# A change to a kernel

A Trainium2 kernel in Tile for eight cores. Each change is traced through the code before it is run; then its result is given, and at the end why.

## The inputs

From the reference program:

~~~python
kernel_name = 'mk_adj_preln_d4_adj_r2_753952'
~~~

The reference program's inputs, by name, type and shape, before any split over the cores:

~~~text
x: bfloat16 [1354, 256]
adj: bfloat16 [1354, 1354]
L0_gnn_Wq: bfloat16 [256, 256]
L0_gnn_bq: bfloat16 [256]
L0_gnn_Wk: bfloat16 [256, 256]
L0_gnn_bk: bfloat16 [256]
L0_gnn_Wv: bfloat16 [256, 256]
L0_gnn_bv: bfloat16 [256]
L1_gnn_W_sa: bfloat16 [256, 256]
L1_gnn_a_sa: bfloat16 [1, 512]
L1_gnn_W_gcnb: bfloat16 [256, 256]
L1_gnn_b_gcnb: bfloat16 [256]
L1_gnn_Wa: bfloat16 [1, 512]
L1_gnn_ba: bfloat16 [1]
L1_gnn_Wb: bfloat16 [1, 512]
L1_gnn_bb: bfloat16 [1]
L2_gnn_W: bfloat16 [256, 256]
L2_gnn_b: bfloat16 [256]
L3_gnn_W: bfloat16 [256, 256]
L3_gnn_U: bfloat16 [256, 256]
~~~

## The kernel

This version passes the check below. Parts that the changes do not touch are left out, as marked.

~~~python
import numpy as np
import ml_dtypes
import concourse.bass as bass
from concourse import mybir
BF = mybir.dt.bfloat16
F32 = mybir.dt.float32
AF = mybir.ActivationFunctionType
OP = mybir.AluOpType
AX = mybir.AxisListType
N, D, NC = 1354, 256, 8
Q = 170
NT = (96, 74)
WT = (96, 80)
NCH = (6, 5)
C0 = (0, 6)
C = 11
BIG = 1.0e30
VW = 258
BANKS = ((0, 3), (3, 3), (6, 3), (9, 2))
TBANKS = (((0, 5), (5, 5), (10, 1)), ((0, 6), (6, 5)))
ALL = [list(range(NC))]
def input_shard_spec():
    return {}
# ... lines 24 to 37 left out
def kernel(tc, ins, outs):
    with tc.manual_schedule():
        _body(tc, ins, outs)
def _body(tc, ins, outs):
# ... lines 42 to 50 left out
    def within(v, lo, hi):
        return nc.s_assert_within(v, lo, hi, skip_runtime_bounds_check_because=why)
# ... lines 53 to 55 left out
    with tc.sbuf_pool(name="sb", bufs=1) as sb, tc.psum_pool(name="ps", bufs=1) as ps:
        def S(shape, dt, name):
            return sb.tile(shape, dt, name=name)
        def bank(name, dt=F32):
            return ps.tile([128, 512 if dt == F32 else 1024], dt, name=name, tag="st", bufs=5)
        def small(name, dt=F32):
            return ps.tile([128, 512 if dt == F32 else 1024], dt, name=name, tag="sm", bufs=3)
# ... lines 63 to 66 left out
        W = {}
        def wtile(nm):
            W[nm] = S([128, 2, D], BF, nm + "_s")
        def loadw(nm, eng):
            if nm not in W:
                wtile(nm)
            eng.dma_start(out=W[nm][:], in_=ins[nm][:, :].rearrange("(k p) f -> p k f", p=128))
        def loadr(nm, n, eng):
            W[nm] = S([1, n], BF, nm + "_s")
            src = ins[nm]
            src = src[:].unsqueeze(0) if len(src.shape) == 1 else src[:, :]
            eng.dma_start(out=W[nm][:], in_=src)
# ... lines 79 to 85 left out
        act.activation(warm_act[:, 0:1], warm_src[0:1, 0:1], AF.Exp)
        def warm(n, cols=512):
            w = small("warm")
            for _ in range(n):
                pe.matmul(w[:, 0:cols], warm_src[:, 0:128], warm_src[:, 0:cols], start=True, stop=True)
        loadw("L0_gnn_Wv", act)
        ident = S([128, 128], BF, "ident")
        onesb = S([128, 176], BF, "onesb")
# ... lines 94 to 119 left out
        ht = {i: S([128, 2, 176], BF, f"ht{i}") for i in (0, 1, 3)}
        gh = [[S([128, NCH[t], VW if i in (0, 3) else D], BF, f"gh{i}{t}") for t in range(2)] for i in range(4)]
        vn = {i: S([96, 2, D], BF, f"vn{i}") for i in (0, 3)}
        gt0 = [S([128, 2, NC, WT[t]], BF, f"gta{t}") for t in range(2)]
        gt3 = [S([128, 2, NC, WT[t]], BF, f"gtd{t}") for t in range(2)]
# ... lines 125 to 141 left out
        with tc.collective(replica_groups=ALL, sems=16, shared_outs=shared) as cc:
            sem = list(cc.sems)
            nsem = [0]
            def send(dst, src, pattern, acquire, **sizes):
                s = sem[nsem[0]]
                nsem[0] += 1
                kw = {"sizes": sizes} if sizes else {}
                inc = cc.remote_dma_broadcast_einops(dst, src, remote_sem=s, repeat=pattern, **kw)
                return (s, inc, acquire)
            def send_all(calls):
                s = sem[nsem[0]]
                total, acquires = 0, []
                for f in calls:
                    i0 = nsem[0]
                    _, inc, acq = f()
                    nsem[0] = i0
                    total += inc
                    acquires += acq
                nsem[0] += 1
                return [(s, total, acquires)]
            def arrive(*tokens):
                for s, inc, acquire in tokens:
                    cc.wait_inc(s, inc, acquire=acquire)
            def send_rows(g, h, t):
                w = WT[t]
                return send(g[t][:, :, 0:D], h[0:w, t, :], "R (a c) f -> S (R a) c f", [g[t][:, :, 0:D]], a=16, c=NCH[t])
            def send_t(g, h, t):
                return send(g[t][:], h[:, :, t * 96:t * 96 + WT[t]], "R p k f -> S p k R f", [g[t][:]])
            def key_t(g, k, c):
                t = 0 if c < 6 else 1
                return g[t][:, k].rearrange("p r f -> p (r f)")[:, c - C0[t]::NCH[t]]
            def key_n(g, c):
                t = 0 if c < 6 else 1
                return g[t][:, c - C0[t]]
            def layernorm(i, src, pre, post, mid=None):
                st, mv, ve, rs, xc = [], [], [], [], []
                for t in range(2):
                    st.append(S([96, 6], F32, f"st{i}{t}"))
                    mv.append(S([96, 2], F32, f"mv{i}{t}"))
                    ve.append(S([96, 1], F32, f"ve{i}{t}"))
                    rs.append(S([96, 1], F32, f"rs{i}{t}"))
                    xc.append(S([96, D], F32, f"xc{i}{t}"))
                def stats(t):
                    dve.bn_stats(st[t][0:NT[t]], src[0:NT[t], t, :])
                def rstd(t):
                    n = NT[t]
                    dve.bn_aggr(mv[t][0:n], st[t][0:n])
                    dve.tensor_scalar(ve[t][0:n], mv[t][0:n, 1:2], 1e-5, None, OP.add)
                    pool.tensor_tensor(rs[t][0:n], ve[t][0:n], mhalf[0:n, 0:1], OP.pow)
                def center(t):
                    n = NT[t]
                    dve.tensor_scalar(xc[t][0:n], src[0:n, t, :], mv[t][0:n, 0:1], 0.0, OP.subtract, OP.max)
                pre(0)
                stats(0)
                rstd(0)
                center(0)
                pre(1)
                stats(1)
                act.mul(hn[i][0:96, 0, :], xc[0][:], rs[0][:])
                send0 = post(0)
                rstd(1)
                if send0:
                    send0()
                center(1)
                if mid:
                    mid(xc)
                dve.tensor_scalar(hn[i][0:74, 1, :], xc[1][0:74], rs[1][0:74], None, OP.mult)
                send1 = post(1)
                if send1:
                    send1()
                return xc, rs
            def transpose_own(i, t, eng):
                n = NT[t]
                pt = small(f"pt{i}{t}", BF)
                v = pt[:, 0:192].rearrange("p (k f) -> p k f", k=2)
                for k in range(2):
                    pe.transpose(v[:, k, 0:n], hn[i][0:n, t, k * 128:k * 128 + 128], ident[0:n, 0:n])
                dst = ht[i][:, :, t * 96:t * 96 + n]
                if eng is act:
                    act.copy(dst, v[:, :, 0:n])
                else:
                    dve.tensor_copy(dst, v[:, :, 0:n])
            def col_of(row_ap, n, p, off):
                for j in range(n):
                    pe.matmul(p[:, off + j:off + j + 1], row_ap[:, j * 128:(j + 1) * 128], onesb[0:1, 0:1],
                              start=True, stop=True, skip_group_check=True)
            def transpose_w(w, dst, tag):
                p = small(tag, BF)
                v = p[:, 0:512].rearrange("p (k f) -> p k f", k=2)
                for dk in range(2):
                    for ek in range(2):
                        pe.transpose(v[:, dk, ek * 128:ek * 128 + 128], w[:, ek, dk * 128:dk * 128 + 128], ident[:])
                act.copy(dst[:], v)
            def matw(lw, rw, dst, scale, tag):
                p = bank(tag)
                v = p[:].rearrange("p (k f) -> p k f", k=2)
                for dk in range(2):
                    for ek in range(2):
                        pe.matmul(v[:, dk, :], lw[:, ek, dk * 128:dk * 128 + 128], rw[:, ek, :],
                                  start=(dk == 0 and ek == 0), stop=(dk == 1 and ek == 1), skip_group_check=True)
                act.mul(dst[:], v, scale)
            def queries(m, hT, t, tag, eng, bias=None):
                n = NT[t]
                p = small(f"{tag}p{t}")
                v = p[:, 0:2 * n].rearrange("p (k f) -> p k f", k=2)
                g = S([128, 2, n], BF, f"{tag}{t}")
                for mk in range(2):
                    for k in range(2):
                        pe.matmul(v[:, mk, :], m[:, k, mk * 128:mk * 128 + 128], hT[:, k, t * 96:t * 96 + n],
                                  start=(mk == 0 and k == 0), stop=(k == 1), skip_group_check=True)
                if bias is None:
                    (act.copy if eng is act else dve.tensor_copy)(g[:], v)
                else:
                    for mk in range(2):
                        if eng is act:
                            act.activation(g[:, mk, :], v[:, mk, :], AF.Identity, bias=bias[:, mk:mk + 1])
                        else:
                            dve.tensor_scalar(g[:, mk, :], v[:, mk, :], bias[:, mk:mk + 1], None, OP.add)
                return g
            def values(i, w, t, eng):
                n = NT[t]
                p = small(f"vp{i}{t}")
                for k in range(2):
                    pe.matmul(p[0:n, 0:D], ht[i][:, k, t * 96:t * 96 + n], w[:, k, :], start=(k == 0), stop=(k == 1))
                (act.copy if eng is act else dve.tensor_copy)(vn[i][0:n, t, :], p[0:n, 0:D])
            Wq, Wk = W["L0_gnn_Wq"], W["L0_gnn_Wk"]
            m0 = S([128, 2, D], BF, "m0")
            matw(Wq, Wk, m0, 1.0 / 16.0, "m0p")
            wvT = S([128, 2, D], BF, "wvT")
            c0 = S([128, 2], F32, "c0")
            e_t0, e_h1, e_h2, e_t3 = [], [], [], []
            adjt = S([128, C, Q], BF, "adjt")
            def adj_blocks(t):
                n = NT[t]
                v = adjn[0:n, t, :].rearrange("p (r f) -> p r f", r=NC)
                dve.tensor_copy(adjb[0][0:n, t], v[:, :, 0:96])
                dve.tensor_copy(adjb[1][0:n, t, :, 0:74], v[:, :, 96:Q])
            adjp = [bank(f"adjp{b}", BF) for b in range(4)]
            def adj_tr(b, t):
                c_, nch = BANKS[b]
                n = NT[t]
                for j in range(nch):
                    kt = 0 if c_ + j < 6 else 1
                    src = adjb[kt][0:n, t].rearrange("p r f -> p (r f)")[:, c_ + j - C0[kt]::NCH[kt]]
                    pe.transpose(adjp[b][:, j * Q + t * 96:j * Q + t * 96 + n], src, ident[0:n, 0:n])
            def adj_evac(b, eng):
                c_, nch = BANKS[b]
                d = adjt[:, c_:c_ + nch, :]
                s = adjp[b][:, 0:nch * Q].rearrange("p (c f) -> p c f", f=Q)
                (act.copy if eng is act else dve.tensor_copy)(d, s)
            c0p = small("c0p")
            def post0(t):
                transpose_own(0, t, act)
                if t == 0:
                    warm(1)
                else:
                    adj_tr(2, 0)
                    adj_tr(3, 0)
                return lambda: e_t0.append(send_t(gt0, ht[0], t))
            def mid0(xc):
                adj_blocks(0)
                adj_tr(0, 0)
                adj_tr(1, 0)
                warm(1, 256)
            transpose_w(W["L0_gnn_Wv"], wvT, "wvp")
            warm(2)
            for m in range(2):
                for k in range(2):
                    pe.matmul(c0p[:, m:m + 1], Wk[:, k, m * 128:m * 128 + 128], bqc[:, k:k + 1],
                              start=(m == 0 and k == 0), stop=(m == 1 and k == 1), skip_group_check=True)
            layernorm(0, xt, lambda t: None, post0, mid0)
            adj_blocks(1)
            act.mul(c0[:], c0p[:, 0:2], 1.0 / 16.0)
            adj_tr(0, 1)
            adj_tr(1, 1)
            adj_evac(0, dve)
            adj_evac(1, act)
            g0 = [queries(m0, ht[0], 0, "g0", dve, c0)]
            adj_tr(2, 1)
            adj_tr(3, 1)
            adj_evac(2, dve)
            g0.append(queries(m0, ht[0], 1, "g0", act, c0))
            adj_evac(3, act)
            values(0, wvT, 0, dve)
            values(0, wvT, 1, act)
            e_h0 = send_all([lambda t=t: send_rows(gh[0], vn[0], t) for t in range(2)])
            late = ("L1_gnn_W_gcnb", "L2_gnn_W", "L3_gnn_W", "L3_gnn_U")
            for nm in late:
                wtile(nm)
                pool.memset(W[nm][:, 0, 0:1], 0.0)
            adjc = S([128, 11, 176], BF, "adjc")
            pool.memset(adjc[:, :, 0:6], 0.0)
            pool.memset(adjc[:, :, 170:176], 1.0)
            pool.memset(adjc[:, 10, :], 0.0)
            diagt = S([128, C, Q], BF, "diagt")
            pool.memset(diagt[:, 0, 0:1], 0.0)
            pool.memset(wcol[:, :, 0:1], 0.0)
            for j, nm in enumerate(("L1_gnn_a_sa", "L1_gnn_Wa", "L1_gnn_Wb")):
                sp.dma_start(out=wcol[:, j, :], in_=ins[nm][:, :].rearrange("o (j p) -> p (o j)", p=128))
            loadw("L1_gnn_W_gcnb", sp)
            loadr("L1_gnn_b_gcnb", D, sp)
            loadr("L2_gnn_b", D, sp)
            sp.dma_start(out=diagt[:], in_=diag_d[:, :, :])
# ... lines 345 to 350 left out
            for nm in late[1:]:
                loadw(nm, sp)
            for h in (hn[1], hn[2], vn[3]):
                pool.memset(h[64:96, 1, :], 0.0)
            pool.memset(yn[64:96, 1, :], 0.0)
            pool.memset(ht[3][:, :, Q:176], 0.0)
            pool.memset(vn1[64:96, 1, :], 0.0)
            pool.memset(vn1[:, :, D + 1:VW], 0.0)
            pool.memset(srn[:], 0.0)
            def view(tile, t, nch):
                return tile[:, 0:nch * NT[t]].rearrange("p (c f) -> p c f", f=NT[t])
            def open_bank(tag, t, b, lhs, rhs, pads=False):
                c_, nch = TBANKS[t][b]
                n = NT[t]
                st = bank(f"{tag}{t}{b}")
                v = view(st, t, nch)
                pads = pads and c_ + nch > 6
                if pads:
                    pe.matmul(v, ident[:], padc[:, c_:c_ + nch].unsqueeze(2).to_broadcast([128, nch, n]),
                              start=True, stop=False, skip_group_check=True)
                pe.matmul(v, lhs[:], rhs[:, c_:c_ + nch, t * 96:t * 96 + n], start=not pads, stop=False, skip_group_check=True)
                return v
            def softmax(i, s, g, gt, between=None, idle=()):
                pm = [S([128, 3, NT[t]], BF, f"pm{i}{t}") for t in range(2)]
                nm = [S([NT[t], 1], BF, f"nm{i}{t}") for t in range(2)]
                et = [S([128, C, NT[t]], BF, f"et{i}{t}") for t in range(2)]
                def dots(t, b, j0=0):
                    c_, nch = TBANKS[t][b]
                    for j in range(j0, nch):
                        for k in range(2):
                            pe.matmul(s[t][b][:, j, :], key_t(gt, k, c_ + j), g[t][:, k, :],
                                      start=False, stop=(j == nch - 1 and k == 1), skip_group_check=True)
                def top(t, b):
                    dve.tensor_reduce(pm[t][:, b, :], s[t][b].rearrange("p c f -> p f c"), AX.X, OP.max)
                def flip(t):
                    p = small(f"mt{i}{t}", BF)
                    for b in range(2):
                        pe.transpose(p[0:NT[t], b * 128:b * 128 + 128], pm[t][:, b, :], ident[:])
                    return p
                def neg(t, p):
                    dve.tensor_reduce(nm[t][:], p[0:NT[t], 0:256], AX.X, OP.max, negate=True)
                def sub(t):
                    n = NT[t]
                    for b, (c_, nch) in enumerate(TBANKS[t]):
                        pe.matmul(s[t][b], nm[t][:].to_broadcast([n, 128]),
                                  ident[0:n, 0:n].unsqueeze(1).to_broadcast([n, nch, n]),
                                  start=False, stop=True, skip_group_check=True)
                    for b, (c_, nch) in enumerate(TBANKS[t]):
                        act.activation(et[t][:, c_:c_ + nch, :], s[t][b], AF.Exp)
                idle = list(idle) + [None] * 4
                run = lambda f: f() if f else None
                dots(0, 0)
                top(0, 0)
                if between:
                    between()
                else:
                    dots(1, 0)
                    top(1, 0)
                dots(0, 2)
                dve.tensor_tensor(pm[0][:, 0, :], s[0][2][:, 0, :], pm[0][:, 0, :], OP.max)
                dots(0, 1)
                top(0, 1)
                if between:
                    dots(1, 0)
                    top(1, 0)
                dots(1, 1)
                run(idle[0])
                p0 = flip(0)
                if not between:
                    top(1, 1)
                neg(0, p0)
                if between:
                    top(1, 1)
                run(idle[1])
                sub(0)
                p1 = flip(1)
                neg(1, p1)
                run(idle[2])
                sub(1)
                return et
            def rowsum(tag, et, t):
                p = small(tag)
                for c in range(C):
                    pe.matmul(p[0:NT[t], 0:1], et[:, c, :], onesb[:, 0:1], start=(c == 0), stop=(c == C - 1), skip_group_check=True)
                return p
            def gather(p, g, w, chunks, n, q0=0):
                v = p[:, 0:2 * n].rearrange("p (k f) -> p k f", k=2)
                for c in chunks:
                    for k in range(2):
                        pe.matmul(v[:, k, :], key_n(g, c)[:, k * 128:k * 128 + 128], w[:, c, q0:q0 + n],
                                  start=(c == 0 and k == 0), stop=(c == C - 1), skip_group_check=True)
                return v
            def evac(v, n, name, eng):
                u = S([128, 2, n], BF, name)
                (act.copy if eng is act else dve.tensor_copy)(u[:], v)
                return u
            def attend(p, et, g, t, width):
                n = NT[t]
                for c in range(C):
                    pe.matmul(p[0:n, 0:width], et[t][:, c, :], key_n(g, c)[:, 0:width],
                              start=(c == 0), stop=(c == C - 1), skip_group_check=True)
            def attend_t(tag, p, et, g, den, eng):
                n = NT[1]
                v = gather(small(f"{tag}p"), g, et[1], range(C), n)
                dp = rowsum(f"{tag}d", den[1], 1)
                u = evac(v, n, tag, eng)
                for k in range(2):
                    pe.matmul(p[0:n, k * 128:k * 128 + 128], u[:, k, :], ident[:], start=(k == 0), stop=(k == 1), skip_group_check=True)
                return dp[0:n, 0:1]
            def project(p, u, w, t, start=True):
                n = NT[t]
                for k in range(2):
                    pe.matmul(p[0:n, 0:D], u[:, k, :], w[:, k, :], start=(start and k == 0), stop=(k == 1), skip_group_check=True)
            bvp = small("bvp")
            pe.matmul(bvp[0:96, 0:D], onesb[0:1, 0:96], W["L0_gnn_bv"][:, :], start=True, stop=True)
            xb = S([96, 2, D], F32, "xb")
            s0 = [[None] * 3, [None] * 2]
            s0[0][0] = open_bank("s0", 0, 0, ident2, adjt, True)
            def between0():
                s0[0][2] = open_bank("s0", 0, 2, ident2, adjt, True)
                s0[0][1] = open_bank("s0", 0, 1, ident2, adjt, True)
                s0[1][0] = open_bank("s0", 1, 0, ident2, adjt, True)
                s0[1][1] = open_bank("s0", 1, 1, ident2, adjt, True)
            wsT = S([128, 2, D], BF, "wsT")
            whl = S([128, 2, 2], BF, "whl")
            wrb = S([96, D], F32, "wrb")
            wlr_p = []
            def weights1a():
                transpose_w(W["L1_gnn_W_sa"], wsT, "wsp")
            def weights1b():
                p = small("wlrp")
                for k in range(2):
                    pe.matmul(p[0:96, 0:D], wcol[:, 0, 2 + k:3 + k].to_broadcast([128, 96]), wsT[:, k, :],
                              start=(k == 0), stop=(k == 1), skip_group_check=True)
                for m in range(2):
                    for k in range(2):
                        pe.matmul(p[:, D + m:D + m + 1], wsT[:, k, m * 128:m * 128 + 128], wcol[:, 0, k:k + 1],
                                  start=(k == 0), stop=(k == 1), skip_group_check=True)
                wlr_p.append(p)
            arrive(*e_t0)
            for t in range(2):
                dve.tensor_tensor(xb[0:NT[t], t, :], bvp[0:NT[t], 0:D], xt[0:NT[t], t, :], OP.add)
            et0 = softmax(0, s0, g0, gt0, between0,
                          [weights1a, lambda: warm(1, 256), lambda: (weights1b(), warm(1, 256))])
            dve.tensor_scalar(whl[:, 0, :], wlr_p[0][:, D:D + 2], 0.99, None, OP.mult)
            dve.tensor_scalar(wrb[:], wlr_p[0][0:96, 0:D], -0.99, None, OP.mult)
            dve.scalar_tensor_tensor(whl[:, 1, :], wlr_p[0][:, D:D + 2], 0.99, whl[:, 0, :], OP.mult, OP.subtract)
            m1 = S([128, C, Q], BF, "m1")
            dve.tensor_scalar(m1[:], adjt[:], 0.0, BIG, OP.is_equal, OP.mult)
            at = S([128, C, Q], BF, "at")
            dve.tensor_scalar(at[:], adjt[:], 0.0, None, OP.not_equal)
            gb_r = S([1, 2], BF, "gb_r")
            wg = S([128, 4, 2], BF, "wg")
            arrive(*e_h0)
            x1 = S([96, 2, D], F32, "x1")
            rd0 = S([96, 2], F32, "rd0")
            o0 = [bank("o00"), bank("o01")]
            attend(o0[0], et0, gh[0], 0, D + 1)
            den0 = [o0[0][0:96, D:D + 1], attend_t("u01", o0[1], et0, gh[0], et0, act)]
            act.copy(gb_r[:, 0:1], W["L1_gnn_ba"][:])
            act.copy(gb_r[:, 1:2], W["L1_gnn_bb"][:])
            act.copy(wg[:], wcol[:, 1:3, :].rearrange("p w j -> p j w"))
            def pre1(t):
                n = NT[t]
                dve.reciprocal(rd0[0:n, t:t + 1], den0[t])
                dve.scalar_tensor_tensor(x1[0:n, t, :], o0[t][0:n, 0:D], rd0[0:n, t:t + 1], xb[0:n, t, :], OP.mult, OP.add)
            def post1(t):
                e_h1.append(send_rows(gh[1], hn[1], t))
                transpose_own(1, t, act)
                slope(t)
                if t == 0:
                    warm(1)
            slb = bank("slb")
            def slope(t):
                n = NT[t]
                for hl in range(2):
                    for k in range(2):
                        pe.matmul(slb[:, t * 96:t * 96 + n], whl[:, hl, k:k + 1].to_broadcast([128, 128]), ht[1][:, k, t * 96:t * 96 + n],
                                  start=(hl == 0 and k == 0), stop=(hl == 1 and k == 1), skip_group_check=True)
            dot_s = S([96, D], F32, "dot_s")
            def dot_r(t, x):
                n = NT[t]
                dve.scalar_tensor_tensor(dot_s[0:n, :], x[0:n], 1.0, wrb[0:n, :], OP.mult, OP.mult, accum_out=dr[0:n, t:t + 1])
            cnt_p = small("cntp")
            for c in range(C):
                pe.matmul(cnt_p[0:1, 0:Q], onesb[:, 0:1], at[:, c, :], start=(c == 0), stop=(c == C - 1), skip_group_check=True)
            cnt = S([1, 2, 176], F32, "cnt")
            pool.memset(cnt[:], 1.0)
            b2f = S([1, D], F32, "b2f")
            pool.tensor_copy(b2f[:], W["L2_gnn_b"][:])
            warm(4)
            xc1, rs1 = layernorm(1, x1, pre1, post1, lambda xc: dot_r(1, xc[1]))
            dot_r(0, xc1[0])
            for t in (1, 0):
                n = NT[t]
                dve.tensor_tensor(srn[0:n, t:t + 1], dr[0:n, t:t + 1], rs1[t][0:n], OP.mult)
            e_s = send_all([lambda t=t: send(gsr[t][:], srn[0:WT[t], t:t + 1], "R (a c) f -> S (R a) c f", [gsr[t][:]], a=16, c=NCH[t])
                            for t in range(2)])
            act.activation(er[:], srn[:], AF.Exp, scale=1.0 / 99.0)
            pool.tensor_copy(vn1[:, :, D], er[:])
            for t in range(2):
                n = NT[t]
                p = small(f"vp1{t}")
                for k in range(2):
                    pe.matmul(p[0:n, 0:D], ht[1][:, k, t * 96:t * 96 + n], W["L1_gnn_W_sa"][:, k, :], start=(k == 0), stop=(k == 1))
                act.mul(vn1[0:n, t, 0:D], p[0:n, 0:D], er[0:n, t:t + 1])
            e_v1 = [send(gv1[t][:], vn1[0:WT[t], t, :], "R (a c) f -> S (R a) c f", [gv1[t][:]], a=16, c=NCH[t]) for t in range(2)]
            act.copy(cnt[0:1, 0, 0:Q], cnt_p[0:1, 0:Q])
            ac = S([128, 11, 176], BF, "ac")
            dve.tensor_scalar(ac[:], adjc[:], 0.0, None, OP.not_equal)
            s3 = S([128, C, Q], BF, "s3")
            def s3_bank(b):
                c_, nch = BANKS[b]
                dve.scalar_tensor_tensor(s3[:, c_:c_ + nch, :], diagt[:, c_:c_ + nch, :], pid16[:, 0:1],
                                         adjt[:, c_:c_ + nch, :], OP.is_equal, OP.add)
            s3_bank(0)
            x1h = S([96, 2, D], F32, "x1h")
            for t in range(2):
                n = NT[t]
                pool.tensor_scalar(x1h[0:n, t, :], x1[0:n, t, :], 0.5, None, OP.add)
            tt_p = bank("ttp")
            arrive(e_h1[0])
            gather(tt_p, gh[1], adjt, range(0, 6), Q)
            arrive(e_h1[1])
            ttv = gather(tt_p, gh[1], adjt, range(6, C), Q)
            tt = evac(ttv, Q, "tts", act)
            gate_p = small("gatep")
            for t in range(2):
                n = NT[t]
                o = gate_p[0:n, t * 4:t * 4 + 2]
                for k in range(2):
                    pe.matmul(gate_p[0:n, t * 4 + 2:t * 4 + 3], ht[1][:, k, t * 96:t * 96 + n], whl[:, 0, k:k + 1],
                              start=(t == 0 and k == 0), stop=(k == 1), skip_group_check=True)
                pe.matmul(o, onesb[0:1, 0:n], gb_r[:], start=False, stop=False, skip_group_check=True)
                for k in range(2):
                    pe.matmul(o, ht[1][:, k, t * 96:t * 96 + n], wg[:, 2 + k, :], start=False, stop=False, skip_group_check=True)
                for k in range(2):
                    pe.matmul(o, tt[:, k, t * 96:t * 96 + n], wg[:, k, :], start=False, stop=(k == 1), skip_group_check=True)
            pb = small("pb")
            first = True
            for t in range(2):
                n = NT[t]
                pe.matmul(pb[0:n, t * D:t * D + D], onesb[0:1, 0:n], W["L1_gnn_b_gcnb"][:, :], start=first, stop=False, skip_group_check=True)
                first = False
                for k in range(2):
                    pe.matmul(pb[0:n, t * D:t * D + D], tt[:, k, t * 96:t * 96 + n], W["L1_gnn_W_gcnb"][:, k, :],
                              start=False, stop=(k == 1), skip_group_check=True)
            wk = S([128, C, Q], F32, "wk")
            et1 = S([128, C, Q], BF, "et1")
            gth = S([96, 4], F32, "gth")
            el = S([96, 2], F32, "el")
            def span(x, t, b):
                c_, nch = TBANKS[t][b]
                return x[t][:, c_:c_ + nch, :]
            arrive(*e_s)
            pa = [bank("pa0"), bank("pa1")]
            def attend1(chunks):
                for c in chunks:
                    for t in range(2):
                        n = NT[t]
                        pe.matmul(pa[t][0:n, 0:D + 1], et1[:, c, t * 96:t * 96 + n], key_n(gv1, c)[:, 0:D + 1],
                                  start=(c == 0), stop=(c == C - 1), skip_group_check=True)
            for b, (c_, nch) in enumerate(BANKS):
                for c in range(c_, c_ + nch):
                    kt = 0 if c < 6 else 1
                    dve.scalar_tensor_tensor(wk[:, c, :], slb[:, 0:Q], gsr[kt][:, c - C0[kt], :], m1[:, c, :], OP.subtract, OP.max)
                act.activation(et1[:, c_:c_ + nch, :], wk[:, c_:c_ + nch, :], AF.Exp, scale=-1.0)
                if b == 1:
                    for t in range(2):
                        n = NT[t]
                        act.activation(gth[0:n, 2 * t:2 * t + 2], gate_p[0:n, 4 * t:4 * t + 2], AF.Tanh, scale=0.5)
                        act.activation(el[0:n, t:t + 1], gate_p[0:n, 4 * t + 2:4 * t + 3], AF.Exp, scale=1.0 / 99.0)
            for t in range(2):
                n = NT[t]
                dve.tensor_scalar(gth[0:n, 2 * t:2 * t + 2], gth[0:n, 2 * t:2 * t + 2], 0.5, 0.5, OP.mult, OP.add)
            yb = S([96, 2, D], F32, "yb")
            y1 = S([96, 2, D], F32, "y1")
            th = [S([96, D], F32, f"th{t}") for t in range(2)]
            x2 = S([96, 2, D], F32, "x2")
            ca = S([96, 2], F32, "ca")
            def y_b(t):
                n = NT[t]
                dve.tensor_scalar(yb[0:n, t, :], pb[0:n, t * D:t * D + D], gth[0:n, 2 * t + 1:2 * t + 2], None, OP.mult)
            def scale_a(pa):
                for t in range(2):
                    n = NT[t]
                    dve.scalar_tensor_tensor(ca[0:n, t:t + 1], el[0:n, t:t + 1], 1e-5, pa[t][0:n, D:D + 1], OP.mult, OP.add)
                for t in range(2):
                    dve.reciprocal(ca[0:NT[t], t:t + 1], ca[0:NT[t], t:t + 1])
                for t in range(2):
                    n = NT[t]
                    dve.tensor_tensor(ca[0:n, t:t + 1], ca[0:n, t:t + 1], gth[0:n, 2 * t:2 * t + 1], OP.mult)
            def y_a(t, pa):
                n = NT[t]
                dve.scalar_tensor_tensor(y1[0:n, t, :], pa[0:n, 0:D], ca[0:n, t:t + 1], yb[0:n, t, :], OP.mult, OP.add)
                act.activation(th[t][0:n, :], y1[0:n, t, :], AF.Tanh, scale=0.5)
            arrive(e_v1[0])
            attend1(range(0, 6))
            arrive(e_v1[1])
            attend1(range(6, C))
            for t in range(2):
                y_b(t)
            scale_a(pa)
            for t in range(2):
                y_a(t, pa[t])
            def pre2(t):
                n = NT[t]
                dve.scalar_tensor_tensor(x2[0:n, t, :], th[t][0:n, :], 0.5, x1h[0:n, t, :], OP.mult, OP.add)
            def post2(t):
                e_h2.append(send_rows(gh[2], hn[2], t))
            deg_p = bank("degp")
            for c in range(11):
                pe.matmul(deg_p[0:1, 0:Q], onesb[:, 0:1], ac[:, c, 6:176], start=(c == 0), stop=(c == 10), skip_group_check=True)
            act.copy(cnt[0:1, 1, 0:Q], deg_p[0:1, 0:Q])
            w3T = S([128, 2, D], BF, "w3T")
            transpose_w(W["L3_gnn_W"], w3T, "w3p")
            warm(2)
            deg4 = small("deg4")
            for t in range(2):
                n = NT[t]
                pe.matmul(deg4[0:n, t:t + 1], cnt[0:1, 1, t * 96:t * 96 + n], onesf[:], start=True, stop=True, skip_group_check=True)
            warm(2)
            layernorm(2, x2, pre2, post2)
            rdeg = S([96, 2], F32, "rdeg")
# ... lines 675 to 678 left out
            nb3 = S([128, C, Q], BF, "nb3")
            dve.tensor_scalar(nb3[:], s3[:], 0.0, -BIG, OP.is_le, OP.mult)
            t1T = S([128, 2, D], BF, "t1T")
            matw(W["L3_gnn_U"], w3T, t1T, 1.0, "t1p")
            o2 = [bank("o20"), bank("o21")]
            for t in range(2):
                pe.matmul(o2[t][0:NT[t], 0:D], cnt[0:1, 0, t * 96:t * 96 + NT[t]], b2f[:], start=True, stop=False, skip_group_check=True)
            m3 = S([128, 2, D], BF, "m3")
            matw(t1T, w3T, m3, 1.0, "m3p")
            u2p = [small("u2p0"), small("u2p1")]
            arrive(e_h2[0])
            for t in range(2):
                gather(u2p[t], gh[2], at, range(0, 6), NT[t], t * 96)
            arrive(e_h2[1])
            u2v = [gather(u2p[t], gh[2], at, range(6, C), NT[t], t * 96) for t in range(2)]
            u2 = [evac(u2v[0], 96, "u20", act), evac(u2v[1], 74, "u21", dve)]
            for t in range(2):
                project(o2[t], u2[t], W["L2_gnn_W"], t, False)
            x3 = S([96, 2, D], F32, "x3")
            def pre3(t):
                n = NT[t]
                dve.scalar_tensor_tensor(x3[0:n, t, :], o2[t][0:n, 0:D], rdeg[0:n, t:t + 1], x2[0:n, t, :], OP.mult, OP.add)
            g3 = []
            def post3(t):
                transpose_own(3, t, act)
                if t == 0:
                    s3b[1].append(open_bank("s3", 1, 1, ident, nb3))
                    warm(1, 256)
                g3.append(queries(m3, ht[3], t, "g3", act if t == 0 else dve))
                if t == 0:
                    warm(1)
                return lambda: e_t3.append(send_t(gt3, ht[3], t))
            s3b = [[open_bank("s3", 0, b, ident, nb3) for b in range(3)], [open_bank("s3", 1, 0, ident, nb3)]]
            warm(4)
            layernorm(3, x3, pre3, post3)
            values(3, W["L3_gnn_W"], 0, act)
            values(3, W["L3_gnn_W"], 1, act)
            e_h3 = send_all([lambda t=t: send_rows(gh[3], vn[3], t) for t in range(2)])
            arrive(*e_t3)
            et3 = softmax(3, s3b, g3, gt3, None, [lambda: warm(2, 256), None, lambda: warm(2, 256)])
            es3 = [S([128, C, NT[t]], BF, f"es3{t}") for t in range(2)]
            for t in range(2):
                for b, (c_, nch) in enumerate(TBANKS[t]):
                    dve.tensor_tensor(span(es3, t, b), span(et3, t, b), s3[:, c_:c_ + nch, t * 96:t * 96 + NT[t]], OP.mult)
            arrive(*e_h3)
            rd3 = S([96, 2], F32, "rd3")
            o3 = [bank("o30"), bank("o31")]
            den30 = rowsum("den30", et3[0], 0)
            attend(o3[0], es3, gh[3], 0, D)
            den3 = [den30[0:96, 0:1], attend_t("u31", o3[1], es3, gh[3], et3, act)]
            e_y = []
            for t in range(2):
                n = NT[t]
                dve.reciprocal(rd3[0:n, t:t + 1], den3[t])
                dve.scalar_tensor_tensor(yn[0:n, t, :], o3[t][0:n, 0:D], rd3[0:n, t:t + 1], x3[0:n, t, :], OP.mult, OP.add)
                e_y.append(send(go[t][:], yn[0:n, t, :], "R p f -> S p R f", [go[t][:]]))
            lo, hi = 0, 96
            for t in range(2):
                arrive(e_y[t])
                sp.dma_start(out=out[0:1190, :].rearrange("(r l) f -> l r f", l=Q)[lo:hi], in_=go[t][:, 0:7, :])
                last = 96 if t == 0 else 68
# ... lines 740 to 742 left out
~~~

## The check

Each version is built for the chip and then run in the instruction-level simulator with its race detector on. The run must end, and the outputs must be finite and agree with the reference within bounds. A version can fail by a data race, a semaphore race, a deadlock, NaN or inf, wrong values, a read of memory that it has not written, or a refusal by the build. The simulator fills memory that was never written with NaN and refuses most reads of bytes that still belong to an earlier tile. Tile gives a tile its slot at its first write; tiles of one tag take their slots in the order in which the code first writes them, while other ready work may be reordered; a deadlock over slots is found when the kernel is built.

## Change 1, to the kernel above

~~~diff
--- before.py
+++ after.py
@@ -322,9 +322,6 @@
             adj_evac(2, dve)
             g0.append(queries(m0, ht[0], 1, "g0", act, c0))
             adj_evac(3, act)
-            values(0, wvT, 0, dve)
-            values(0, wvT, 1, act)
-            e_h0 = send_all([lambda t=t: send_rows(gh[0], vn[0], t) for t in range(2)])
             late = ("L1_gnn_W_gcnb", "L2_gnn_W", "L3_gnn_W", "L3_gnn_U")
             for nm in late:
                 wtile(nm)
@@ -370,7 +367,7 @@
                               start=True, stop=False, skip_group_check=True)
                 pe.matmul(v, lhs[:], rhs[:, c_:c_ + nch, t * 96:t * 96 + n], start=not pads, stop=False, skip_group_check=True)
                 return v
-            def softmax(i, s, g, gt, between=None, idle=()):
+            def softmax(i, s, g, gt_e, between=None, idle=()):
                 pm = [S([128, 3, NT[t]], BF, f"pm{i}{t}") for t in range(2)]
                 nm = [S([NT[t], 1], BF, f"nm{i}{t}") for t in range(2)]
                 et = [S([128, C, NT[t]], BF, f"et{i}{t}") for t in range(2)]
@@ -397,20 +394,25 @@
                                   start=False, stop=True, skip_group_check=True)
                     for b, (c_, nch) in enumerate(TBANKS[t]):
                         act.activation(et[t][:, c_:c_ + nch, :], s[t][b], AF.Exp)
+                gt, e_t = gt_e
                 idle = list(idle) + [None] * 4
                 run = lambda f: f() if f else None
+                arrive(e_t[0])
                 dots(0, 0)
                 top(0, 0)
                 if between:
-                    between()
+                    between[2]()
+                    between[0]()
                 else:
                     dots(1, 0)
                     top(1, 0)
+                arrive(e_t[1])
                 dots(0, 2)
                 dve.tensor_tensor(pm[0][:, 0, :], s[0][2][:, 0, :], pm[0][:, 0, :], OP.max)
                 dots(0, 1)
                 top(0, 1)
                 if between:
+                    between[1]()
                     dots(1, 0)
                     top(1, 0)
                 dots(1, 1)
@@ -422,9 +424,13 @@
                 if between:
                     top(1, 1)
                 run(idle[1])
+                if not between:
+                    p1 = flip(1)
+                    neg(1, p1)
                 sub(0)
-                p1 = flip(1)
-                neg(1, p1)
+                if between:
+                    p1 = flip(1)
+                    neg(1, p1)
                 run(idle[2])
                 sub(1)
                 return et
@@ -461,14 +467,16 @@
                 n = NT[t]
                 for k in range(2):
                     pe.matmul(p[0:n, 0:D], u[:, k, :], w[:, k, :], start=(start and k == 0), stop=(k == 1), skip_group_check=True)
-            bvp = small("bvp")
-            pe.matmul(bvp[0:96, 0:D], onesb[0:1, 0:96], W["L0_gnn_bv"][:, :], start=True, stop=True)
-            xb = S([96, 2, D], F32, "xb")
             s0 = [[None] * 3, [None] * 2]
             s0[0][0] = open_bank("s0", 0, 0, ident2, adjt, True)
+            def values0():
+                values(0, wvT, 0, dve)
+                values(0, wvT, 1, act)
+                e_h0.extend(send_all([lambda t=t: send_rows(gh[0], vn[0], t) for t in range(2)]))
             def between0():
                 s0[0][2] = open_bank("s0", 0, 2, ident2, adjt, True)
                 s0[0][1] = open_bank("s0", 0, 1, ident2, adjt, True)
+            def between1():
                 s0[1][0] = open_bank("s0", 1, 0, ident2, adjt, True)
                 s0[1][1] = open_bank("s0", 1, 1, ident2, adjt, True)
             wsT = S([128, 2, D], BF, "wsT")
@@ -487,11 +495,15 @@
                         pe.matmul(p[:, D + m:D + m + 1], wsT[:, k, m * 128:m * 128 + 128], wcol[:, 0, k:k + 1],
                                   start=(k == 0), stop=(k == 1), skip_group_check=True)
                 wlr_p.append(p)
-            arrive(*e_t0)
+            e_h0 = []
+            bvp = small("bvp")
+            xb = S([96, 2, D], F32, "xb")
+            def bias_v():
+                pe.matmul(bvp[0:96, 0:D], onesb[0:1, 0:96], W["L0_gnn_bv"][:, :], start=True, stop=True)
+            et0 = softmax(0, s0, g0, (gt0, e_t0), (between0, between1, values0),
+                          [weights1a, bias_v, lambda: (weights1b(), warm(1, 256))])
             for t in range(2):
                 dve.tensor_tensor(xb[0:NT[t], t, :], bvp[0:NT[t], 0:D], xt[0:NT[t], t, :], OP.add)
-            et0 = softmax(0, s0, g0, gt0, between0,
-                          [weights1a, lambda: warm(1, 256), lambda: (weights1b(), warm(1, 256))])
             dve.tensor_scalar(whl[:, 0, :], wlr_p[0][:, D:D + 2], 0.99, None, OP.mult)
             dve.tensor_scalar(wrb[:], wlr_p[0][0:96, 0:D], -0.99, None, OP.mult)
             dve.scalar_tensor_tensor(whl[:, 1, :], wlr_p[0][:, D:D + 2], 0.99, whl[:, 0, :], OP.mult, OP.subtract)
@@ -517,9 +529,8 @@
             def post1(t):
                 e_h1.append(send_rows(gh[1], hn[1], t))
                 transpose_own(1, t, act)
-                slope(t)
                 if t == 0:
-                    warm(1)
+                    slope(t)
             slb = bank("slb")
             def slope(t):
                 n = NT[t]
@@ -538,7 +549,12 @@
             pool.memset(cnt[:], 1.0)
             b2f = S([1, D], F32, "b2f")
             pool.tensor_copy(b2f[:], W["L2_gnn_b"][:])
-            warm(4)
+            pb = bank("pb")
+            for t in range(2):
+                n = NT[t]
+                pe.matmul(pb[0:n, t * D:t * D + D], onesb[0:1, 0:n], W["L1_gnn_b_gcnb"][:, :], start=(t == 0), stop=False, skip_group_check=True)
+            act.copy(cnt[0:1, 0, 0:Q], cnt_p[0:1, 0:Q])
+            warm(3)
             xc1, rs1 = layernorm(1, x1, pre1, post1, lambda xc: dot_r(1, xc[1]))
             dot_r(0, xc1[0])
             for t in (1, 0):
@@ -546,6 +562,10 @@
                 dve.tensor_tensor(srn[0:n, t:t + 1], dr[0:n, t:t + 1], rs1[t][0:n], OP.mult)
             e_s = send_all([lambda t=t: send(gsr[t][:], srn[0:WT[t], t:t + 1], "R (a c) f -> S (R a) c f", [gsr[t][:]], a=16, c=NCH[t])
                             for t in range(2)])
+            tt_p = bank("ttp")
+            arrive(e_h1[0])
+            gather(tt_p, gh[1], adjt, range(0, 3), Q)
+            slope(1)
             act.activation(er[:], srn[:], AF.Exp, scale=1.0 / 99.0)
             pool.tensor_copy(vn1[:, :, D], er[:])
             for t in range(2):
@@ -555,7 +575,6 @@
                     pe.matmul(p[0:n, 0:D], ht[1][:, k, t * 96:t * 96 + n], W["L1_gnn_W_sa"][:, k, :], start=(k == 0), stop=(k == 1))
                 act.mul(vn1[0:n, t, 0:D], p[0:n, 0:D], er[0:n, t:t + 1])
             e_v1 = [send(gv1[t][:], vn1[0:WT[t], t, :], "R (a c) f -> S (R a) c f", [gv1[t][:]], a=16, c=NCH[t]) for t in range(2)]
-            act.copy(cnt[0:1, 0, 0:Q], cnt_p[0:1, 0:Q])
             ac = S([128, 11, 176], BF, "ac")
             dve.tensor_scalar(ac[:], adjc[:], 0.0, None, OP.not_equal)
             s3 = S([128, C, Q], BF, "s3")
@@ -568,33 +587,9 @@
             for t in range(2):
                 n = NT[t]
                 pool.tensor_scalar(x1h[0:n, t, :], x1[0:n, t, :], 0.5, None, OP.add)
-            tt_p = bank("ttp")
-            arrive(e_h1[0])
-            gather(tt_p, gh[1], adjt, range(0, 6), Q)
+            gather(tt_p, gh[1], adjt, range(3, 6), Q)
             arrive(e_h1[1])
             ttv = gather(tt_p, gh[1], adjt, range(6, C), Q)
-            tt = evac(ttv, Q, "tts", act)
-            gate_p = small("gatep")
-            for t in range(2):
-                n = NT[t]
-                o = gate_p[0:n, t * 4:t * 4 + 2]
-                for k in range(2):
-                    pe.matmul(gate_p[0:n, t * 4 + 2:t * 4 + 3], ht[1][:, k, t * 96:t * 96 + n], whl[:, 0, k:k + 1],
-                              start=(t == 0 and k == 0), stop=(k == 1), skip_group_check=True)
-                pe.matmul(o, onesb[0:1, 0:n], gb_r[:], start=False, stop=False, skip_group_check=True)
-                for k in range(2):
-                    pe.matmul(o, ht[1][:, k, t * 96:t * 96 + n], wg[:, 2 + k, :], start=False, stop=False, skip_group_check=True)
-                for k in range(2):
-                    pe.matmul(o, tt[:, k, t * 96:t * 96 + n], wg[:, k, :], start=False, stop=(k == 1), skip_group_check=True)
-            pb = small("pb")
-            first = True
-            for t in range(2):
-                n = NT[t]
-                pe.matmul(pb[0:n, t * D:t * D + D], onesb[0:1, 0:n], W["L1_gnn_b_gcnb"][:, :], start=first, stop=False, skip_group_check=True)
-                first = False
-                for k in range(2):
-                    pe.matmul(pb[0:n, t * D:t * D + D], tt[:, k, t * 96:t * 96 + n], W["L1_gnn_W_gcnb"][:, k, :],
-                              start=False, stop=(k == 1), skip_group_check=True)
             wk = S([128, C, Q], F32, "wk")
             et1 = S([128, C, Q], BF, "et1")
             gth = S([96, 4], F32, "gth")
@@ -610,19 +605,55 @@
                         n = NT[t]
                         pe.matmul(pa[t][0:n, 0:D + 1], et1[:, c, t * 96:t * 96 + n], key_n(gv1, c)[:, 0:D + 1],
                                   start=(c == 0), stop=(c == C - 1), skip_group_check=True)
-            for b, (c_, nch) in enumerate(BANKS):
+            def scores1(b):
+                c_, nch = BANKS[b]
                 for c in range(c_, c_ + nch):
                     kt = 0 if c < 6 else 1
                     dve.scalar_tensor_tensor(wk[:, c, :], slb[:, 0:Q], gsr[kt][:, c - C0[kt], :], m1[:, c, :], OP.subtract, OP.max)
+            def exp1(b):
+                c_, nch = BANKS[b]
                 act.activation(et1[:, c_:c_ + nch, :], wk[:, c_:c_ + nch, :], AF.Exp, scale=-1.0)
-                if b == 1:
-                    for t in range(2):
-                        n = NT[t]
-                        act.activation(gth[0:n, 2 * t:2 * t + 2], gate_p[0:n, 4 * t:4 * t + 2], AF.Tanh, scale=0.5)
-                        act.activation(el[0:n, t:t + 1], gate_p[0:n, 4 * t + 2:4 * t + 3], AF.Exp, scale=1.0 / 99.0)
-            for t in range(2):
-                n = NT[t]
-                dve.tensor_scalar(gth[0:n, 2 * t:2 * t + 2], gth[0:n, 2 * t:2 * t + 2], 0.5, 0.5, OP.mult, OP.add)
+            for b in range(4):
+                scores1(b)
+            exp1(0)
+            tt = evac(ttv, Q, "tts", act)
+            exp1(1)
+            gate_p = small("gatep")
+            for t in range(2):
+                n = NT[t]
+                for k in range(2):
+                    pe.matmul(gate_p[0:n, t * 4 + 2:t * 4 + 3], ht[1][:, k, t * 96:t * 96 + n], whl[:, 0, k:k + 1],
+                              start=(t == 0 and k == 0), stop=(k == 1), skip_group_check=True)
+                pe.matmul(gate_p[0:n, t * 4:t * 4 + 2], onesb[0:1, 0:n], gb_r[:], start=False, stop=False, skip_group_check=True)
+                for k in range(2):
+                    pe.matmul(gate_p[0:n, t * 4:t * 4 + 2], ht[1][:, k, t * 96:t * 96 + n], wg[:, 2 + k, :],
+                              start=False, stop=False, skip_group_check=True)
+            arrive(e_v1[0])
+            attend1(range(0, 3))
+            for t in range(2):
+                n = NT[t]
+                for k in range(2):
+                    pe.matmul(gate_p[0:n, t * 4:t * 4 + 2], tt[:, k, t * 96:t * 96 + n], wg[:, k, :],
+                              start=False, stop=(k == 1), skip_group_check=True)
+            attend1(range(3, 6))
+            for t in range(2):
+                n = NT[t]
+                for k in range(2):
+                    pe.matmul(pb[0:n, t * D:t * D + D], tt[:, k, t * 96:t * 96 + n], W["L1_gnn_W_gcnb"][:, k, :],
+                              start=False, stop=(k == 1), skip_group_check=True)
+            exp1(2)
+            for t in range(2):
+                n = NT[t]
+                dve.tensor_scalar(gth[0:n, 2 * t:2 * t + 1], gate_p[0:n, 4 * t:4 * t + 1], -60.0, None, OP.max)
+                act.activation(gth[0:n, 2 * t:2 * t + 1], gth[0:n, 2 * t:2 * t + 1], AF.Exp, scale=-1.0)
+                act.activation(gth[0:n, 2 * t + 1:2 * t + 2], gate_p[0:n, 4 * t + 1:4 * t + 2], AF.Tanh, scale=0.5)
+                act.activation(el[0:n, t:t + 1], gate_p[0:n, 4 * t + 2:4 * t + 3], AF.Exp, scale=1.0 / 99.0)
+            exp1(3)
+            for t in range(2):
+                n = NT[t]
+                dve.tensor_scalar(gth[0:n, 2 * t:2 * t + 1], gth[0:n, 2 * t:2 * t + 1], 1.0, None, OP.add)
+                dve.tensor_scalar(gth[0:n, 2 * t + 1:2 * t + 2], gth[0:n, 2 * t + 1:2 * t + 2], 0.5, 0.5, OP.mult, OP.add)
+                dve.tensor_scalar(el[0:n, t:t + 1], el[0:n, t:t + 1], 1e-5, None, OP.mult)
             yb = S([96, 2, D], F32, "yb")
             y1 = S([96, 2, D], F32, "y1")
             th = [S([96, D], F32, f"th{t}") for t in range(2)]
@@ -634,18 +665,13 @@
             def scale_a(pa):
                 for t in range(2):
                     n = NT[t]
-                    dve.scalar_tensor_tensor(ca[0:n, t:t + 1], el[0:n, t:t + 1], 1e-5, pa[t][0:n, D:D + 1], OP.mult, OP.add)
+                    dve.tensor_scalar(ca[0:n, t:t + 1], pa[t][0:n, D:D + 1], el[0:n, t:t + 1], gth[0:n, 2 * t:2 * t + 1], OP.add, OP.mult)
                 for t in range(2):
                     dve.reciprocal(ca[0:NT[t], t:t + 1], ca[0:NT[t], t:t + 1])
-                for t in range(2):
-                    n = NT[t]
-                    dve.tensor_tensor(ca[0:n, t:t + 1], ca[0:n, t:t + 1], gth[0:n, 2 * t:2 * t + 1], OP.mult)
             def y_a(t, pa):
                 n = NT[t]
                 dve.scalar_tensor_tensor(y1[0:n, t, :], pa[0:n, 0:D], ca[0:n, t:t + 1], yb[0:n, t, :], OP.mult, OP.add)
                 act.activation(th[t][0:n, :], y1[0:n, t, :], AF.Tanh, scale=0.5)
-            arrive(e_v1[0])
-            attend1(range(0, 6))
             arrive(e_v1[1])
             attend1(range(6, C))
             for t in range(2):
@@ -714,8 +740,7 @@
             values(3, W["L3_gnn_W"], 0, act)
             values(3, W["L3_gnn_W"], 1, act)
             e_h3 = send_all([lambda t=t: send_rows(gh[3], vn[3], t) for t in range(2)])
-            arrive(*e_t3)
-            et3 = softmax(3, s3b, g3, gt3, None, [lambda: warm(2, 256), None, lambda: warm(2, 256)])
+            et3 = softmax(3, s3b, g3, (gt3, e_t3), None, [lambda: warm(1), lambda: warm(1), lambda: warm(1)])
             es3 = [S([128, C, NT[t]], BF, f"es3{t}") for t in range(2)]
             for t in range(2):
                 for b, (c_, nch) in enumerate(TBANKS[t]):
~~~

### Trace

1. The diff, in order.
- `values(0, ...)` and the `e_h0` send leave the prologue and become `values0`, run inside softmax 0 (tags "sm" `vp00`, `vp01`; `vn[0]`, `gh[0]`).
- `softmax` takes `gt_e = (gt, e_t)`, waits on the two halves separately, calls three hooks, and for softmax 3 moves `flip(1)`/`neg(1)` ahead of `sub(0)`.
- `bvp` is first written by `bias_v` at `idle[1]`; the `xb` adds follow the softmax.
- `slope(0)` stays in `post1`, and `slope(1)` goes after the first part of the `tt_p` gather.
- `pb` moves from "sm" to "st" and its bias matmuls come earlier; the `cnt` row 0 copy comes earlier.
- The `tt_p` gather splits into 0–2, 3–5 and 6–10.
- The layer 1 scores, exps, gate matmuls and `attend1` calls are interleaved anew; `gth`, `el` and `ca` change formula.
- The fillers of softmax 3 change.

2. Split waits. Does any `dots` read a half that has not arrived? `key_t` picks `gt[0]` for c < 6. After `arrive(e_t[0])`, `dots(0, 0)` covers chunks 0–4. In softmax 3, `dots(1, 0)` covers (0, 6), chunks 0–5. Both stay in `gt[0]`. `arrive(e_t[1])` precedes `dots(0, 2)`, chunk 10, and `dots(0, 1)`, chunks 5–9. In softmax 0, `dots(1, 0)` comes later still. Each token's acquire names its own `g[t][:]`. `layernorm` calls both sends before it returns, so `e_t[0]` and `e_t[1]` exist. Closed.

3. Semaphores. Does moving `send_all` renumber them? `e_t0` takes 0 and 1 and `e_h0` still takes 2, since no other send lies between. The total is 2+1+2+1+2+2+2+1+2 = 15 of 16. Can ranks block each other, with the `e_h0` send now after `arrive(e_t[0])`? Every rank issues both `e_t0` sends in `layernorm`, ahead of any wait. `arrive(e_h1[0])` now precedes the `e_v1` sends, but the `e_h1` sends in `post1` depend on neither. No cycle across ranks.

4. Names. `values0` closes over `e_h0`, which is assigned `[]` before `softmax` runs, and `extend` fills it before `arrive(*e_h0)`. `gt` is assigned in `softmax` before the first `dots` call. `between` is a tuple of three: `[2]`, `[0]`, `[1]` run in that order, so `s0[0][2]` and `s0[0][1]` exist before their dots, and `s0[1][*]` before theirs.

5. "sm", three slots, in softmax 0. First writes: `vp00`, `vp01`, `wsp`, `mt00`, `bvp`, `mt01`, `wlrp`, `warm`. The evacuations release `vp00`, `vp01` and `wsp`, and `neg(0)` releases `mt00` before `bias_v` in code order. `bvp` lives until the `xb` adds after the softmax. At the last `warm`, `bvp` and `wlrp` are live, and `neg(1)` frees `mt01`: three. Would a strict rotation send `warm` to the slot of `bvp`? Then PE waits on the `xb` adds, which stand right after `neg(1)` on VectorE and need only `bvp`, `xt` and that queue. No cycle either way.

6. "sm" later. `u01p`, `u01d`, `cntp`, `warm`, `pt10`, `pt11`, `vp10`, `vp11`, `gatep`. `u01d` is held until `pre1(1)`, and `cntp` is now released by a copy that stands before `layernorm`, so pressure falls. `pool.memset(cnt[:], 1.0)` precedes that copy, so row 0 is not overwritten with ones. `pb` is gone from this tag. In softmax 3, `mt30`, one warm and `mt31` fit.

7. "st", five slots. First writes after softmax 0: `o00`, `o01`, `pb`, `slb`, `ttp`, `pa0`, `pa1`, `degp`. Five are occupied at `ttp`. `pa0` and `pa1` take slots released by `pre1(0)` and `pre1(1)`, whose reads depend on nothing in `pa`. The peak is then `pb`, `slb`, `ttp`, `pa0`, `pa1` = 5. `degp` follows all `attend1` matmuls and can use `slb` or `ttp`, or `pb` after `y_b`; none of these releases waits for `degp`. No slot cycle.

8. Accumulation in `pb`. t=0 has `start=True` on columns 0–255; t=1 has `start=False` on 256–511 of the same bank. The Trainium skill (PSUM) says `first_mm` clears the bits of the whole bank in the written quadrants, and a later matmul overwrites where a bit is clear. 96 and 74 rows both touch quadrants 0–2, so t=1 overwrites. The later `tt` matmuls are `start=False` and add. The `warm`, `slope` and gather matmuls between lie in other banks. Only `y_b` reads, after the adds.

9. Split gather and slope. `gather(..., range(0, 3), Q)` starts at c=0, k=0; the ranges 3–5 and 6–10 never start, and stop falls at c=10. Chunks 0–5 follow `e_h1[0]`, 6–10 follow `e_h1[1]`. `slope(1)` starts its own group in `slb`, clearing bits only; the columns of `slope(0)` are complete and keep their data. `scores1` reads `slb[:, 0:Q]` after both, and `gsr` after `arrive(e_s)`.

10. Layer 1 attention. `attend1(range(0, 3))` reads `et1` chunks 0–2, written by `exp1(0)`, BANKS[0] = (0, 3). `attend1(range(3, 6))` follows `exp1(1)`. Chunks 6–10 follow `exp1(2)` and `exp1(3)`, (6, 3) and (9, 2), and `arrive(e_v1[1])`. `pa` starts at c=0 and stops at 10. `tt` is evacuated on ScalarE before the gate and `pb` matmuls that read it; its PE producers stand ahead of them, so there is no cycle.

11. `gate_p`. Its first matmul (t=0, k=0, column 2) starts and clears quadrants 0–2; columns 0–1 and 4–6 are then overwritten at first touch and later added to. The reads now come from two engines: VectorE `OP.max` on column 4t, ScalarE on 4t+1 and 4t+2. Could the t=1 VectorE read meet the t=0 ScalarE reads in one bank? The Trainium skill (PSUM) counts read against read as a collision. Tile's bank tracker, however, serializes any same-bank pair of two engines within a tensor. That closes it.

12. Formula. `gth` column 2t becomes 1 + exp(-max(g, -60)); `el` becomes 1e-5·exp(...). `ca` = 1/((pa_den + el)·(1 + e^-g)), which is sigmoid(g) over the old denominator. The old code had 0.5·tanh(g/2)+0.5, the same function. The clamp bounds the exponential near 1.1e26, leaving about 3e12 of headroom in fp32. The two pointer scalars of the new `tensor_scalar` are both F32 `[n, 1]`, sharing a dtype as the VectorE page asks, with one PSUM tensor input. Scaling of `el` follows its activation and precedes `scale_a`. Column 2t+1 still gets tanh, then 0.5, 0.5, and feeds `y_b`.

13. Softmax 3 reorder. `flip(1)` reads `pm[1]` blocks 0 and 1, written by `top(1, 0)` and `top(1, 1)`; both stand earlier. `neg(1)` writes `nm[1]`, used only by `sub(1)`. The sums are unchanged.

14. Weighing. No read lacks its producer, both PSUM tags stay within 3 and 5, and the algebra is preserved. The riskiest new access is the two-engine read of `gate_p`, closed by Tile's same-bank ordering; next comes `bvp` living across softmax 0, closed by `neg(1)` releasing `mt01` before the last `warm`. Left-out lines hold the `vn[0]` pad rows, which this change does not touch. The forecast is a pass.

Verdict before the run: it passes the check (chance of passing: 85 in 100).

### Result

The version passed the check.

## Why change 1 passed

A near version produced NaN or inf:

~~~text
concourse.bass_interp.WorkerFailure: Worker process crashed during simulation: 1 (exit code 1)
Worker 1 raised bass_rust.NonfiniteError: dt.float32@gatep_677_set:[[512, 96], [1, 1]]_acted has 4 nonfinite elements, 4.166666666666666%
~~~

From that version to this one:

~~~diff
--- before.py
+++ after.py
@@ -645,5 +645,6 @@
             for t in range(2):
                 n = NT[t]
-                act.activation(gth[0:n, 2 * t:2 * t + 1], gate_p[0:n, 4 * t:4 * t + 1], AF.Exp, scale=-1.0)
+                dve.tensor_scalar(gth[0:n, 2 * t:2 * t + 1], gate_p[0:n, 4 * t:4 * t + 1], -60.0, None, OP.max)
+                act.activation(gth[0:n, 2 * t:2 * t + 1], gth[0:n, 2 * t:2 * t + 1], AF.Exp, scale=-1.0)
                 act.activation(gth[0:n, 2 * t + 1:2 * t + 2], gate_p[0:n, 4 * t + 1:4 * t + 2], AF.Tanh, scale=0.5)
                 act.activation(el[0:n, t:t + 1], gate_p[0:n, 4 * t + 2:4 * t + 3], AF.Exp, scale=1.0 / 99.0)
~~~

The change replaces a gate that cannot overflow, `AF.Tanh` scaled by 0.5 and shifted by 0.5, with `1 + exp(-g)` placed in the denominator of `ca`. A strongly negative gate is the weak spot: fp32 `exp` overflows once its argument passes about 88.7.

The line that keeps it finite is `dve.tensor_scalar(gth[...], gate_p[...], -60.0, None, OP.max)`. The following `AF.Exp` then yields at most exp(60), about 1.14e26, and `scale_a` multiplies that by `pa[t][0:n, D:D + 1]` plus `el` with a factor of about 3e12 to spare. At the clamp the gate is about 1e-26, so the clamp costs nothing visible.

The near version fed `gate_p` straight to `AF.Exp` with `scale=-1.0`. Its message reports 4 nonfinite elements in an activation of `gatep` over 96 rows and one column (4/96 = 4.1667%), which is the t=0 call. The message names no column. The other two activations of `gate_p` stand unchanged in the version that passed, so the replaced line is the one at fault: on that worker four gates lay below about -88.

The deciding rule, no nonfinite value on the way, comes from the check and the message. An infinite factor might still have given `ca` = 0 on a chip; not run.

The trace in hindsight. The forecast was right. Step 12 decided it: it bounds the exponential at about 1.1e26 and finds the headroom of 3e12, both correct on recount.

Step 7 counts high, on the safe side: "The peak is then `pb`, `slb`, `ttp`, `pa0`, `pa1` = 5". In code order `scores1` and `evac(ttv, ...)` have read `slb` and `ttp` before the first `attend1`, leaving `pb`, `pa0`, `pa1`: three. Its "Five are occupied at `ttp`" is three by the same count, because `layernorm` calls `pre1(0)` and `pre1(1)`, the readers of `o00` and `o01`, before `post1(0)` first writes `slb`. Since the engines run apart, five remains a valid upper bound, and the tag has five slots.

Step 14 ranks "the two-engine read of `gate_p`" as riskiest; the near run shows the overflow was, and step 12's clamp closes it. The semaphore total of 15 and the column clears in steps 8 and 11 recount correctly. The pass settles the slot doubts of steps 5 to 7 for the build. The `vn[0]` pad rows rest on left-out lines.

To carry over. When a bounded gate such as tanh is rewritten as `1 + exp(-g)` inside a denominator, check that the argument is clamped before the `Exp`, and that the clamped value times its other factors stays within fp32.
